# A change to a kernel

A Trainium2 kernel in Tile for eight cores. Each change is traced through the code before it is run; then its result is given, and at the end why.

## The inputs

From the reference program:

~~~python
kernel_name = 'mk_recurrent_d1_jaxref_r4_c27aff'
~~~

The reference program's inputs, by name, type and shape, before any split over the cores:

~~~text
L0_attn_hidden_states: bfloat16 [2, 2048, 1024]
L0_attn_w_qkv: bfloat16 [1536, 1024]
L0_attn_b_qkv: bfloat16 [1536]
L0_attn_w_dense: bfloat16 [1024, 1024]
L0_attn_b_dense: bfloat16 [1024]
L0_ffn_W: bfloat16 [1024, 1024]
L0_ffn_b: bfloat16 [1024]
L0_ffn_A: bfloat16 [1024, 32]
L0_ffn_Bmat: bfloat16 [32, 1024]
L0_ffn_LiMEs: bfloat16 [8, 32]
~~~

## The kernel

This version passes the check below.

~~~python
import numpy as np
import ml_dtypes
import concourse.tile as tile
import concourse.bass as bass
from concourse import mybir
A = mybir.AluOpType
F = mybir.ActivationFunctionType
BF = mybir.dt.bfloat16
F32 = mybir.dt.float32
PSUM = bass.MemoryType.PSUM
X = mybir.AxisListType.X
GROUPS = [list(range(8))]
S = 2048
CH = 256
def input_shard_spec():
    return {
        "L0_attn_w_qkv": (("core_b", "hbm"), None),
        "L0_attn_b_qkv": (("core_b", "hbm"),),
    }
def _consts():
    d = np.arange(0, 32, 2, dtype=np.float32) / 32
    inv = 1.0 / (np.float32(1000000.0) ** d)
    fr = np.outer(np.arange(S, dtype=np.float32), inv)
    emb = np.concatenate([fr, fr], -1).T
    cos = np.tile(np.cos(emb), (4, 1))
    sin = np.tile(np.sin(emb), (4, 1))
    eye = np.eye(128, dtype=np.float32)
    rot32 = np.zeros((32, 32), np.float32)
    for m in range(32):
        if m < 16:
            rot32[m + 16, m] = -1.0
        else:
            rot32[m - 16, m] = 1.0
    rot = np.kron(np.eye(4, dtype=np.float32), rot32)
    reps = []
    for g in range(2):
        r = np.zeros((128, 128), np.float32)
        p = np.zeros((128, 128), np.float32)
        r[32 * g : 32 * g + 32] = np.tile(np.eye(32, dtype=np.float32), (1, 4))
        p[32 * g : 32 * g + 32] = np.tile(rot32, (1, 4))
        reps += [r, p]
    mats = np.concatenate([eye, rot] + reps, 1)
    bf = ml_dtypes.bfloat16
    return mats.astype(bf), np.stack([cos, sin], 1).astype(bf)
def _segments(c):
    q0 = 2 * c
    whole = [(j, 0, 256, 0, False) for j in range(max(0, q0 - 6), q0)]
    segs = [(q0, 0, 128, 0, True), (q0, 128, 128, 0, False), (q0 + 1, 128, 128, 0, True)]
    if c < 4:
        return segs + whole
    j = q0 - 7
    segs.append((j, 0, 128, 0, False))
    segs += whole
    segs.append((j, 128, 128 if c in (5, 7) else 64, 64, False))
    segs.append((j - 1, 0, 64, 64, False))
    if c >= 6:
        segs.append((3, 0, 256, 64, False))
    return segs
def _slots(c):
    slots, cur, used = [], [], 0
    for kt, q, n, p0, tri in _segments(c):
        while n:
            take = min(n, 512 - used)
            cur.append((kt, q, take, p0, tri, used))
            used += take
            q += take
            n -= take
            if used == 512:
                slots.append((cur, used))
                cur, used = [], 0
    if cur:
        slots.append((cur, used))
    return slots
NORM2_SAFE = 1.5625
BIAS_SAFE = 0.5
PAIR_FROM = 5
MIN_FILL = 1.2
PE_SLOW = 1.24
class _Clock:
    def __init__(self):
        self.pe = self.act = self.dve = self.dma = 0.0
    def mm(self, cost, ready=0.0):
        self.pe = max(self.pe, ready) + cost * PE_SLOW
        return self.pe
    def on(self, eng, cost, ready):
        t = max(getattr(self, eng), ready + 0.1) + cost
        setattr(self, eng, t)
        return t
    def load(self, kb, transpose=False):
        self.dma += kb / 284.0 + 0.12 if transpose else kb / 322.0
        return self.dma + 1.0
class _Fill:
    def __init__(self, ck):
        self.q = []
        self.ck = ck
        self.late = []
        self.cur = None
        self.forced = False
        self.warm = None
        self.hook = lambda: None
    def add(self, gen, ready=0.0, key=0):
        e = [gen, ready, key]
        self.q.append(e)
        self.q.sort(key=lambda v: v[2])
        return e
    def step(self, e):
        try:
            e[1] = next(e[0]) or 0.0
        except StopIteration:
            self.q.remove(e)
    def pull(self, until):
        while self.ck.pe + 0.25 <= until:
            e = next((e for e in self.q if e[2] == 0 and e[1] <= self.ck.pe), None)
            if e is not None:
                self.step(e)
                continue
            e = self.cur
            if e not in self.q or e[1] > self.ck.pe:
                e = self.cur = next((e for e in self.q if e[1] <= self.ck.pe), None)
            if e is None:
                t = min((e[1] for e in self.q), default=1e9)
                if t + 0.25 > until:
                    return
                self.ck.pe = t
                continue
            self.step(e)
            self.hook()
    def drain(self, e):
        self.forced = True
        while e in self.q:
            if self.warm and e[1] > self.ck.pe + 0.4:
                self.warm(int((e[1] - self.ck.pe - 0.3) / 0.08))
            self.ck.pe = max(self.ck.pe, e[1])
            self.step(e)
            self.hook()
        self.forced = False
    def run_late(self, now):
        due = [v for v in self.late if v[0] <= now]
        self.late = [v for v in self.late if v[0] > now]
        for _, f in due:
            f()
def kernel(tc, ins, outs):
    nc = tc.nc
    x = ins["L0_attn_hidden_states"]
    wqkv, bqkv = ins["L0_attn_w_qkv"], ins["L0_attn_b_qkv"]
    wd, bd = ins["L0_attn_w_dense"], ins["L0_attn_b_dense"]
    W, b, Am, Bm, Li = (ins["L0_ffn_" + k] for k in ("W", "b", "A", "Bmat", "LiMEs"))
    out = outs[0]
    mats_np, cs_np = _consts()
    mats_d = nc.inline_tensor(mats_np, name="mats_c")
    cs_d = nc.inline_tensor(cs_np, name="cossin_c")
    pid = nc.sync.partition_id()
    bq_i = pid // 4
    ET = mybir.EngineType
    from contextlib import ExitStack
    with ExitStack() as st:
        P1 = st.enter_context(tc.tile_pool(name="p1", bufs=1))
        P2 = st.enter_context(tc.tile_pool(name="p2", bufs=2))
        P3 = st.enter_context(tc.tile_pool(name="p3", bufs=3))
        P4 = st.enter_context(tc.tile_pool(name="p4", bufs=4))
        PP = st.enter_context(tc.tile_pool(name="pp", bufs=3))
        PS = st.enter_context(tc.tile_pool(name="psnd", bufs=5))
        ps_s = st.enter_context(tc.tile_pool(name="ps_s", bufs=5, space=PSUM))
        ps_c = st.enter_context(tc.tile_pool(name="ps_c", bufs=1, space=PSUM))
        ps_m = st.enter_context(tc.tile_pool(name="ps_m", bufs=2, space=PSUM))
        st.enter_context(tc.manual_schedule(engines={ET.PE, ET.Activation, ET.SP, ET.DVE, ET.Pool}))
        mats = P1.tile([128, 768], BF, name="mats")
        eye, rot = mats[:, 0:128], mats[:, 128:256]
        neg = P1.tile([128, 33], BF, name="neg")
        rep = [(mats[:, 256 + 256 * g : 384 + 256 * g], mats[:, 384 + 256 * g : 512 + 256 * g]) for g in range(2)]
        wqT = P1.tile([128, 8, 384], BF, name="wqT")
        wkv = P1.tile([128, 8, 4, 32], BF, name="wkv")
        wrow = P1.tile([128, 384], BF, name="wrow")
        QT = [P1.tile([128, S], BF, name=f"QT{g}") for g in range(2)]
        KT = [P1.tile([128, S], BF, name=f"KT{g}") for g in range(2)]
        V = P1.tile([128, 16, 64], BF, name="V")
        xoT = P1.tile([128, 8, 512], BF, name="xoT")
        WT = P1.tile([128, 8, 1024], BF, name="WT")
        wdT = P1.tile([128, 8, 1024], BF, name="wdT")
        AW = P1.tile([128, 8, 40], BF, name="AW")
        LiT = P1.tile([32, 8], BF, name="LiT")
        LiS = P1.tile([8, 32], BF, name="LiS")
        Baug = P1.tile([128, 1024], BF, name="Baug")
        pick = P1.tile([128, 32], BF, name="pick")
        Vz = P1.tile([128, 8, 64], BF, name="Vz")
        onesz = P1.tile([128, 32], BF, name="onesz")
        rowsb = [P1.tile([128, 512], BF, name=f"rows{i}") for i in range(2)]
        b8 = P1.tile([1, 8], BF, name="b8")
        zpT = P1.tile([128, 512], BF, name="zpT")
        zT = P1.tile([32, 512], BF, name="zT")
        u_t = P1.tile([128, 8, 512], BF, name="u_t")
        xres = P1.tile([128, 8, 512], BF, name="xres")
        xo = [u_t[:, 2 * i : 2 * i + 2, :].rearrange("p a f -> p (a f)") for i in range(4)]
        ones = P1.tile([128, 128], BF, name="ones")
        tril = P1.tile([128, 128], BF, name="tril")
        mhalf = P1.tile([128, 4], F32, name="mhalf")
        rall = P1.tile([128, 16, 8], F32, name="rall")
        mxs = P1.tile([128, 8, 3], F32, name="mxs")
        mx = P1.tile([128, 3], F32, name="mx")
        bqr = P1.tile([1, 384], BF, name="bqr", tag="T")
        gr = P1.tile([128, 4], F32, name="gr")
        bnd = P1.tile([1, 1], F32, name="bnd")
        unsafe = P1.tile([1, 1], mybir.dt.int32, name="unsafe")
        UNITS = [(0, 256), (256, 256), (512, 512), (1024, 512), (1536, 512)]
        nu = len(UNITS)
        stb = [P1.tile([128, n // 128, 128], BF, name=f"stb{i}") for i, (r, n) in enumerate(UNITS)]
        cst = {}
        xt = {}
        ck = _Clock()
        ck.dma = 0.8
        at = {}
        fill = _Fill(ck)
        dq = []
        def dve_work(lead=1.0):
            while dq and ck.dve < ck.pe + lead and dq[0][0] <= max(ck.dve, ck.pe) + 0.1:
                dq.pop(0)[1]()
        fill.hook = dve_work
        def load_x(u):
            r0, n = UNITS[u]
            xt[u] = []
            for r in range(r0, r0 + n, 256):
                t_ = P4.tile([128, 2, 1024], BF, name="xt", tag="xt")
                nc.sync.dma_start(t_[:], x[bass.ds(bq_i, 1), r : r + 256, :].rearrange("o (n p) d -> p (o n) d", p=128))
                xt[u] += [t_[:, 0, :], t_[:, 1, :]]
                at["x", u, (r - r0) // 256] = ck.load(512)
        xTs = {}
        def load_xT(u):
            r0, n = UNITS[u]
            xTs[u] = P3.tile([128, 8, 512], BF, name="xT", tag="xT")[:, :, 0:n]
            nc.sync.dma_start_transpose(xTs[u], x[bass.ds(bq_i, 1), r0 : r0 + n, :].rearrange("o t d -> (o t) d"))
            at["xT", u] = ck.load(2 * n, True)
        def load_cs(u, eng):
            r0, n = UNITS[u]
            cst[u] = P2.tile([128, 2, 512], BF, name="cst", tag="cst")[:, :, 0:n]
            eng.dma_start(cst[u], cs_d[:, :, r0 : r0 + n])
            at["cs", u] = ck.load(n / 2)
        load_x(0)
        nc.sync.dma_start_transpose(wqT[:], wqkv[:, :])
        at["wq"] = ck.load(768, True)
        load_xT(0)
        nc.sync.dma_start(mats[:], mats_d[:, :])
        at["mats"] = ck.load(200)
        load_cs(0, nc.sync)
        bq2 = bqkv[:].rearrange("(o g c) -> o g c", o=1, g=2)
        nc.gpsimd.memset(ones[:], 1.0)
        nc.gpsimd.memset(mhalf[:], -0.5)
        nc.gpsimd.memset(neg[:], 0.0)
        nc.gpsimd.memset(neg[:, 0:2], -1.0)
        nc.gpsimd.memset(neg[:, 32:33], -1.0)
        nc.gpsimd.memset(wrow[:], 0.0)
        nc.scalar.dma_start(wrow[2:3, 0:256].rearrange("p (g c) -> p g c", g=2), bq2[:, :, 0:128])
        nc.scalar.dma_start(wrow[2:3, 256:384].rearrange("p (a g c) -> p a g c", a=2, g=2)[:, 0], bq2[:, :, 128:160])
        nc.scalar.dma_start(wrow[2:3, 256:384].rearrange("p (a g c) -> p a g c", a=2, g=2)[:, 1], bq2[:, :, 160:192])
        load_x(1)
        load_xT(1)
        nc.sync.dma_start(bqr[:], bqkv[:].unsqueeze(0))
        load_cs(1, nc.sync)
        load_x(2)
        load_xT(2)
        load_cs(2, nc.sync)
        load_x(3)
        load_xT(3)
        load_cs(3, nc.sync)
        for s_ in stb:
            nc.gpsimd.memset(s_[:], 0.0)
        nc.gpsimd.affine_select(tril[:], ones[:], [[1, 128]], A.is_ge, 0.0, base=0, channel_multiplier=-1)
        for r_ in rowsb:
            nc.gpsimd.memset(r_[:], 0.0)
        nc.gpsimd.memset(zpT[:], 0.0)
        nc.gpsimd.memset(zpT[32:33, :], 1.0)
        nc.gpsimd.memset(Baug[:], 0.0)
        nc.gpsimd.memset(pick[:], 0.0)
        nc.gpsimd.memset(pick[64:65, :], 1.0)
        nc.gpsimd.memset(Vz[0:64, :, :], 0.0)
        nc.gpsimd.memset(onesz[0:64, :], 0.0)
        nc.gpsimd.memset(onesz[64:128, :], 1.0)
        whi = P2.tile([128, 512], BF, name="whi", tag="raw")[0:33, 0:384]
        nc.gpsimd.memset(gr[:], 0.0)
        def proj_sums():
            wv4 = wqT[:].rearrange("p k (g c) -> p k g c", g=2)
            nc.gpsimd.tensor_copy(wkv[:, :, 0:2, :], wv4[:, :, :, 128:160])
            nc.gpsimd.tensor_copy(wkv[:, :, 2:4, :], wv4[:, :, :, 160:192])
            pws = ps_m.tile([128, 512], F32, name="pws", tag="m")
            for k in range(8):
                nc.tensor.matmul(pws[0:33, 0:256], lhsT=neg[:], rhs=wv4[:, k, :, 0:128], start=(k == 0), stop=False, skip_group_check=True)
            for k in range(8):
                nc.tensor.matmul(pws[0:33, 256:384], lhsT=neg[:], rhs=wkv[:, k, :, :].rearrange("p a c -> p (a c)"), start=False, stop=(k == 7), skip_group_check=True)
            ck.mm(1.5, at["wq"])
            nc.scalar.copy(whi[32:33, :], pws[32:33, 0:384])
            nc.scalar.copy(wrow[0:2, :], pws[0:2, 0:384])
            nc.vector.tensor_tensor(wrow[32:33, :], pws[32:33, 0:384], whi[32:33, :], op=A.subtract)
        def score_bound():
            pg = ps_m.tile([128, 4, 32], F32, name="pgram", tag="m")
            for k in range(8):
                for a in range(3):
                    for h in range(4):
                        w = wqT[:, k, 192 * a + 32 * h : 192 * a + 32 * h + 32] if a < 2 else wkv[:, k, h, :]
                        nc.tensor.matmul(pg[32 * h : 32 * h + 32, a, :], lhsT=w, rhs=w, start=(k == 0 and a == 0), stop=(k == 7 and a == 2),
                                         tile_position=(0, 32 * h), skip_group_check=True)
                ck.mm(0.06)
                if k < 7:
                    yield
            nc.vector.tensor_reduce(gr[:, 0:3], pg[:, 0:3, :], axis=X, op=A.add, apply_absolute_value=True)
            nc.vector.tensor_reduce(gr[0:1, 3:4], bqr[:], axis=X, op=A.max, apply_absolute_value=True)
            nc.vector.tensor_scalar(gr[0:1, 3:4], gr[0:1, 3:4], NORM2_SAFE / BIAS_SAFE, None, op0=A.mult)
            nc.vector.tensor_reduce(mx[:, 2:3], gr[:], axis=X, op=A.max)
            ck.on("dve", 0.5, ck.pe)
        def warm(n, pool=ps_c, tag="cd"):
            pw_ = pool.tile([128, 512], F32, name="warm", tag=tag)
            for _ in range(n):
                nc.tensor.matmul(pw_[:, 0:128], lhsT=ones[:], rhs=ones[:], start=True, stop=True)
        rstd = [P1.tile([128, n // 128], F32, name=f"rs{i}") for i, (r, n) in enumerate(UNITS)]
        rsb = [P1.tile([128, n // 128], BF, name=f"rsb{i}") for i, (r, n) in enumerate(UNITS)]
        def ln_stats(src, mv):
            stt = P3.tile([128, 2, 6], F32, name="stt", tag="stt")
            for k in range(2):
                nc.vector.bn_stats(stt[:, k, :], src[:, 512 * k : 512 * k + 512])
            nc.vector.bn_aggr(mv, stt[:])
        def stats(u):
            nt = UNITS[u][1] // 128
            E = nc.vector if u < 2 else nc.gpsimd
            mv = P3.tile([128, 4, 2], F32, name="mv", tag="mv")
            ve = P3.tile([128, 4], F32, name="ve", tag="ve")
            stt = {}
            def act_tile(i):
                nb = P3.tile([128, 1], F32, name="nb", tag="nb")
                jk = P2.tile([128, 1024], BF, name="jk", tag="xn")
                nc.scalar.activation(jk[:], xt[u][i], F.Copy, scale=-1.0 / 32768, accum_out=nb[:])
                nc.scalar.activation(jk[:], xt[u][i], F.Square, scale=1.0 / 32, bias=nb[:], accum_out=mv[:, i, 1:2])
                E.tensor_scalar(mv[:, i, 0:1], nb[:], -32.0, None, op0=A.mult)
                at["sa", u] = ck.on("act", 1.9, at["x", u, i // 2])
            def half(i, k):
                if k == 0 and 0 < u < 4 and max(ck.act, at["x", u, i // 2]) + 2.2 < max(ck.dve, at["x", u, i // 2]) + 1.3:
                    stt[i] = None
                    act_tile(i)
                elif k == 0:
                    stt[i] = P3.tile([128, 2, 6], F32, name="stt", tag="stt")
                if stt[i] is not None:
                    nc.vector.bn_stats(stt[i][:, k, :], xt[u][i][:, 512 * k : 512 * k + 512])
                    ck.on("dve", 0.61, at["x", u, i // 2])
                    if k == 1:
                        nc.vector.bn_aggr(mv[:, i, :], stt[i][:])
                        ck.dve += 0.2
                if i < nt - 1 or k == 0:
                    return
                s_, v = stb[u], ve[:, 0:nt]
                E.tensor_scalar(v, mv[:, 0:nt, 1], 1e-5, None, op0=A.add)
                nc.gpsimd.tensor_tensor(rstd[u][:], v, mhalf[:, 0:nt], op=A.pow)
                E.tensor_copy(s_[:, :, 0], mv[:, 0:nt, 0])
                E.tensor_copy(s_[:, :, 32], mv[:, 0:nt, 0])
                E.tensor_tensor(s_[:, :, 1], mv[:, 0:nt, 0], s_[:, :, 0], op=A.subtract)
                E.tensor_copy(rsb[u][:], rstd[u][:])
                E.tensor_tensor(s_[:, :, 2], v, rstd[u][:], op=A.mult)
                at["st", u] = max(ck.dve, at.get(("sa", u), 0.0)) + (1.5 if u < 2 else 2.3)
            for i in range(nt):
                for k in range(2):
                    dq.append((at["x", u, i // 2], lambda i=i, k=k: half(i, k)))
        def prep(u):
            r0, n = UNITS[u]
            nt = n // 128
            tok = slice(r0, r0 + n)
            first = u < 2
            fsm = n / 2400.0
            pst, ptag = (ps_s, "sc") if u == 0 else (ps_m, "m")
            def evac(o, i, ready, rate=1.0):
                ca, cd_ = 0.05 + n / 1200, 0.07 + rate * n / 960
                if max(ck.act, ready) + ca <= max(ck.dve, ready) + cd_:
                    nc.scalar.copy(o, i)
                    return ck.on("act", ca, ready)
                nc.vector.tensor_copy(o, i)
                return ck.on("dve", cd_, ready)
            def scaled(dst, src, ready):
                m = src.shape[0]
                if ck.act + 0.05 + n / 1200 < max(ck.dve, ready) + n / 1600:
                    raw = P2.tile([128, 512], BF, name="raw", tag="raw")[0:m, 0:n]
                    nc.scalar.copy(raw, src)
                    ready, src = ck.on("act", 0.05 + n / 1200, ready), raw
                    c1 = 0.07 + n / 1920
                else:
                    c1 = tt
                nc.vector.tensor_tensor(dst[:, 1, 0:n], src, sin[0:m, :], op=A.mult)
                nc.vector.tensor_tensor(dst[:, 0, 0:n], src, cos[0:m, :], op=A.mult)
                return ck.on("dve", 2 * c1, max(ready, tcr))
            tt = 0.07 + n / 960
            def have_stats():
                while ("st", u) not in at:
                    if fill.forced:
                        dq.pop(0)[1]()
                    else:
                        yield max(ck.pe + 0.5, at["x", u, nt // 2 - 1])
                yield max(at["st", u], at["mats"])
            late = u < 2
            cos = sin = rows = tcr = None
            def per_token():
                nonlocal cos, sin, rows, tcr
                pt = pst.tile([128, 2, 512], BF, name="pt", tag=ptag)
                for i in range(nt):
                    nc.tensor.transpose(pt[:, 0, 128 * i : 128 * i + 128], stb[u][:, i, :], eye)
                    nc.tensor.transpose(pt[:, 1, 128 * i : 128 * i + 128], rsb[u][:, i : i + 1].to_broadcast([128, 128]), eye)
                t = ck.mm(0.1 * nt)
                rows = rowsb[u % 2]
                rB = P2.tile([128, 512], BF, name="rB", tag="rB")
                crs = P2.tile([128, 2, 512], BF, name="crs", tag="crs")
                t = evac(rB[:, 0:n], pt[:, 1, 0:n], t, 0.5)
                evac(rows[0:33, 0:n], pt[0:33, 0, 0:n], t, 0.5)
                E = nc.vector if first else nc.gpsimd
                for a in range(2):
                    E.tensor_tensor(crs[:, a, 0:n], cst[u][:, a, :], rB[:, 0:n], op=A.mult)
                tcr = ck.on("dve", 0.14 + n / 960, t) if first else t + 2.4
                cos, sin = crs[:, 0, 0:n], crs[:, 1, 0:n]
            if not late:
                yield from have_stats()
                per_token()
            def gap():
                if u == 0 and dq and dq[0][0] < ck.dve + 0.3:
                    dq.pop(0)[1]()
            yield at["xT", u]
            pk = pst.tile([128, 512], F32, name="pk", tag=ptag)[:, 0:n]
            for k in range(8):
                nc.tensor.matmul(pk, lhsT=wkv[:, k, :, :].rearrange("p a c -> p (a c)"), rhs=xTs[u][:, k, :], start=(k == 0), stop=False)
                ck.mm(fsm)
                yield
            if late:
                yield from have_stats()
                per_token()
                gap()
            nc.tensor.matmul(pk, lhsT=wrow[:, 256:384], rhs=rows[:, 0:n], start=False, stop=True)
            t = ck.mm(fsm)
            tk = P2.tile([128, 2, 512], BF, name="tk", tag="tk")
            vT = P2.tile([128, 512], BF, name="vT", tag="vT")
            tvr = evac(vT[:, 0:n], pk, t)
            tkr = scaled(tk, pk, t)
            gap()
            yield
            pqs = {}
            def q_proj(g):
                pq = pst.tile([128, 512], F32, name="pq", tag=ptag)[:, 0:n]
                for k in range(8):
                    nc.tensor.matmul(pq, lhsT=wqT[:, k, 192 * g : 192 * g + 128], rhs=xTs[u][:, k, :], start=(k == 0), stop=False)
                    ck.mm(fsm)
                    yield
                nc.tensor.matmul(pq, lhsT=wrow[:, 128 * g : 128 * g + 128], rhs=rows[:, 0:n], start=False, stop=True)
                t = ck.mm(fsm)
                tq = P2.tile([128, 2, 512], BF, name="tq", tag="tq")
                pqs[g] = tq, scaled(tq, pq, t)
                if g == 0:
                    gap()
                yield
            kfree = {}
            def k_rep(g):
                pr = pst.tile([128, 512], F32, name="pr", tag=ptag)[:, 0:n]
                nc.tensor.matmul(pr, lhsT=rep[g][0], rhs=tk[:, 0, 0:n], start=True, stop=False)
                nc.tensor.matmul(pr, lhsT=rep[g][1], rhs=tk[:, 1, 0:n], start=False, stop=True)
                t = ck.mm(2 * fsm)
                at["k", u, g] = evac(KT[g][:, tok], pr, t)
            def q_rot(g):
                p2 = pst.tile([128, 512], F32, name="p2", tag=ptag)[:, 0:n]
                nc.tensor.matmul(p2, lhsT=rot, rhs=pqs[g][0][:, 1, 0:n], start=True, stop=True)
                t = ck.mm(fsm)
                nc.vector.tensor_tensor(QT[g][:, tok], p2, pqs[g][0][:, 0, 0:n], op=A.add)
                at["q", u, g] = ck.on("dve", tt, t)
            def v_tr():
                pv = pst.tile([128, 4, 128], BF, name="pv", tag=ptag)
                for i in range(nt):
                    nc.tensor.transpose(pv[:, i, :], vT[:, 128 * i : 128 * i + 128], eye)
                t = ck.mm(0.05 * nt)
                nc.vector.tensor_tensor(V[:, r0 // 128 : r0 // 128 + nt, :], pv[:, 0:nt, 64:128], rstd[u][:].unsqueeze(2).to_broadcast([128, nt, 64]), op=A.mult)
                ck.on("dve", 0.3, t)
                if r0 < 1024:
                    kt = slice(r0 // 128, r0 // 128 + nt)
                    nc.gpsimd.tensor_copy(Vz[64:128, kt, :], V[64:128, kt, :])
            yield from q_proj(0)
            yield from q_proj(1)
            yield max(tkr, pqs[0][1] - 0.8)
            k_rep(0)
            yield
            k_rep(1)
            yield pqs[0][1]
            q_rot(0)
            yield max(tvr, pqs[1][1] - 0.3)
            v_tr()
            yield pqs[1][1]
            q_rot(1)
        own = {}
        def own_stats(i):
            mv = P4.tile([128, 2], F32, name="mvo", tag="mvo")
            rs = P4.tile([128, 1], F32, name="rso", tag="rso")
            ln_stats(xo[i], mv[:])
            nc.gpsimd.tensor_scalar(rs[:], mv[:, 1:2], 1e-5, None, op0=A.add)
            nc.gpsimd.tensor_tensor(rs[:], rs[:], mhalf[:, 0:1], op=A.pow)
            own[i] = mv, rs
            ck.on("dve", 1.29, at["xo"])
        def own_apply(i):
            mv, rs = own[i]
            xn = P2.tile([128, 1024], BF, name="xn", tag="xn")
            nc.vector.tensor_scalar(xn[:], xo[i], mv[:, 0:1], rs[:], op0=A.subtract, op1=A.mult)
            nc.sync.dma_start_transpose(xoT[:, :, 128 * i : 128 * i + 128], xn[:])
            ck.on("dve", 0.46, at["xo"])
            ck.load(256, True)
        def load_own():
            for bb in range(2):
                for h in range(2):
                    src = x[bb, 1024 * h : 1024 * h + 1024, :].rearrange("(c s t) d -> s c t d", s=8, t=32)[bass.ds(pid, 1)]
                    nc.sync.dma_start(xo[2 * bb + h], src.rearrange("s c t d -> (s c) t d"))
                    at["xo"] = ck.load(256)
        def load_res():
            for bb in range(2):
                for o in range(2):
                    j = 32 * (2 * bb + o)
                    src = x[bb, :, 512 * o : 512 * o + 512].rearrange("(c s t) d -> s t c d", s=8, t=32)[bass.ds(pid, 1)]
                    nc.sync.dma_start(xres[j : j + 32, :, :], src.rearrange("s t c d -> (s t) c d"))
        def load_small():
            nc.sync.dma_start(AW[:, :, 0:32], Am[:, :].rearrange("(k p) r -> p k r", p=128))
            nc.sync.dma_start(LiS[:], Li[:, :])
            nc.sync.dma_start(Baug[0:32, :], Bm[:, :])
            nc.sync.dma_start(Baug[32:33, :], b[:].unsqueeze(0))
            nc.sync.dma_start(Baug[64:65, :], bd[:].unsqueeze(0))
            nc.sync.dma_start(b8[:], b[0:8].unsqueeze(0))
        def router():
            yield max(at["wd"], at["W"], at["small"]) + 2.0
            for i, t_ in enumerate((xTs[4][:, 0, 510:512], wdT[:, 7, 1022:1024], xTs[3][:, 0, 510:512])):
                nc.gpsimd.tensor_copy(mxs[:, i, 0:2], t_)
            nc.vector.tensor_copy(AW[:, :, 32:40], WT[:, :, 0:8])
            eyef = P1.tile([128, 128], F32, name="eyef")
            nc.gpsimd.tensor_copy(eyef[:], eye)
            onef = P1.tile([2, 128], F32, name="onef")
            nc.gpsimd.memset(onef[:], 1.0)
            pl = ps_m.tile([32, 8], BF, name="pl", tag="m")
            nc.tensor.transpose(pl[:], LiS[:], eye[0:8, 0:8])
            nc.vector.tensor_copy(LiT[:], pl[:])
            pz = ps_m.tile([32, 512], F32, name="pz", tag="m")
            for k in range(8):
                nc.tensor.matmul(pz[:], lhsT=AW[:, k, 0:32], rhs=xoT[:, k, :], start=(k == 0), stop=(k == 7))
                ck.mm(0.22)
                yield
            nc.vector.tensor_copy(zT[:], pz[:])
            xa = xoT[:].rearrange("p k (a two) -> p k a two", two=2)
            za = zT[:].rearrange("p (a two) -> p a two", two=2)
            hs = P1.tile([128, 2, 2, 8], F32, name="hs")
            yield ck.on("dve", 0.8, ck.pe) + 0.8
            fill.drain(bound[0])
            for u in range(2):
                ph = ps_m.tile([128, 16], F32, name="ph", tag="m")
                for k in range(8):
                    nc.tensor.matmul(ph[:, 0:8], lhsT=xa[:, k, 128 * u : 128 * u + 128, 1], rhs=AW[:, k, 32:40], start=(k == 0), stop=False)
                nc.tensor.matmul(ph[:, 0:8], lhsT=ones[0:1, :], rhs=b8[:], start=False, stop=True)
                nc.tensor.matmul(ph[:, 8:16], lhsT=za[:, 128 * u : 128 * u + 128, 1], rhs=LiT[:], start=True, stop=True)
                nc.vector.tensor_copy(hs[:, u, :, :].rearrange("p a e -> p (a e)"), ph[:])
                ck.mm(0.4)
                yield
            for a in range(2):
                nc.vector.tensor_reduce(mx[:, a : a + 1], hs[:, :, a, :], axis=mybir.AxisListType.XY, op=A.max, apply_absolute_value=True)
            with tc.collective(replica_groups=GROUPS, shared_outs=[mxs[:]], sems=1) as cc:
                (recv,) = cc.sems
                n = cc.remote_dma_broadcast_einops(mxs[:], mx[:], remote_sem=recv, repeat="R p f -> S p R f")
                cc.wait_inc(recv, n, acquire=[mxs[:]])
            yield max(ck.pe, ck.dve) + 5.5
            mg = P1.tile([128, 3], F32, name="mg")
            nc.vector.tensor_reduce(mg[:], mxs[:].rearrange("p r a -> p a r"), axis=X, op=A.max)
            pm = ps_m.tile([3, 128], F32, name="pm", tag="m")
            nc.tensor.transpose(pm[:], mg[:], eyef[:])
            m2 = P1.tile([3, 1], F32, name="m2")
            nc.vector.tensor_reduce(m2[:], pm[:], axis=X, op=A.max)
            nc.vector.tensor_scalar(m2[:], m2[:], 1e-6, None, op0=A.max)
            nc.gpsimd.dma_start(bnd[:], m2[2:3, :])
            nc.gpsimd.tensor_scalar(unsafe[:], bnd[:], NORM2_SAFE, None, op0=A.is_gt)
            r2 = P1.tile([2, 1], F32, name="r2")
            nc.vector.reciprocal(r2[:], m2[0:2, :])
            dg = P1.tile([2, 2], F32, name="dg")
            nc.vector.tensor_scalar(dg[:], eyef[0:2, 0:2], r2[:], 0.5, op0=A.mult, op1=A.mult)
            yield ck.on("dve", 0.8, ck.pe) + 2.0
            pb = ps_m.tile([128, 2], F32, name="pb", tag="m")
            nc.tensor.matmul(pb[:], lhsT=onef[:], rhs=dg[:], start=True, stop=True)
            sc2 = P1.tile([128, 2], F32, name="sc2")
            nc.vector.tensor_copy(sc2[:], pb[:])
            lg = P1.tile([128, 2, 8], F32, name="lg")
            nc.vector.tensor_scalar(lg[:], hs[:, :, 0, :], sc2[:, 0:1], None, op0=A.mult)
            nc.vector.scalar_tensor_tensor(lg[:], hs[:, :, 1, :], sc2[:, 1:2], lg[:], op0=A.mult, op1=A.add)
            m8 = P1.tile([128, 2, 8], F32, name="m8")
            sm = P1.tile([128, 2, 1], F32, name="sm")
            nc.vector.tensor_reduce(sm[:], lg[:], axis=X, op=A.max)
            nc.vector.tensor_tensor(lg[:], lg[:], sm[:].to_broadcast([128, 2, 8]), op=A.subtract)
            yield ck.on("dve", 0.8, ck.pe) + 0.8
            nc.scalar.activation(lg[:], lg[:], F.Exp)
            nc.vector.tensor_reduce(sm[:], lg[:], axis=X, op=A.add)
            nc.vector.reciprocal(sm[:], sm[:])
            nc.vector.tensor_tensor(lg[:], lg[:], sm[:].to_broadcast([128, 2, 8]), op=A.mult)
            for u in range(2):
                nc.vector.max(m8[:, u, :], lg[:, u, :])
            mk = P1.tile([128, 2, 8], F32, name="mk")
            nc.vector.tensor_tensor(mk[:], lg[:], m8[:, :, 1:2].to_broadcast([128, 2, 8]), op=A.subtract)
            yield ck.on("dve", 0.8, ck.pe) + 0.8
            nc.scalar.activation(mk[:], mk[:], F.Exp, scale=-2.0)
            nc.vector.tensor_scalar(mk[:], mk[:], 1.0, None, op0=A.add)
            nc.vector.reciprocal(mk[:], mk[:])
            nc.vector.tensor_tensor(mk[:], mk[:], lg[:], op=A.mult)
            nc.vector.tensor_reduce(sm[:], mk[:], axis=X, op=A.add)
            nc.vector.tensor_scalar(sm[:], sm[:], 1e-9, None, op0=A.add)
            nc.vector.reciprocal(sm[:], sm[:])
            wb = P1.tile([128, 2, 8], BF, name="wb")
            nc.vector.tensor_tensor(wb[:], mk[:], sm[:].to_broadcast([128, 2, 8]), op=A.mult)
            yield ck.on("dve", 0.8, ck.pe) + 2.0
            pw = ps_m.tile([8, 2, 128], BF, name="pw", tag="m")
            for u in range(2):
                nc.tensor.transpose(pw[:, u, :], wb[:, u, :], eye)
            wT = P1.tile([8, 256], BF, name="wT")
            nc.vector.tensor_scalar(wT[:], pw[:].rearrange("p u a -> p (u a)"), 0.5, None, op0=A.mult)
            yield ck.on("dve", 0.8, ck.pe) + 2.0
            pp = ps_m.tile([32, 256], F32, name="pp", tag="m")
            nc.tensor.matmul(pp[:], lhsT=LiS[:], rhs=wT[:], start=True, stop=True)
            nc.vector.tensor_tensor(zpT[0:32, :].rearrange("p (a two) -> p a two", two=2), za,
                                    pp[:].unsqueeze(2).to_broadcast([32, 256, 2]), op=A.mult)
            ck.on("dve", 0.6, ck.pe)
            routed.append(True)
            for c in range(8):
                if c in half:
                    gates[c] = fill.add(gate(c), ck.pe + 1.0, 100 + 10 * c)
                elif c not in started:
                    gates[c] = early[c]
                    early[c][2] = 100 + 10 * c
            fill.q.sort(key=lambda v: v[2])
        TILES4 = [(bb, o, 32 * (2 * bb + o), slice(512 * o, 512 * o + 512)) for bb in range(2) for o in range(2)]
        def gate(c):
            pg = ps_m.tile([128, 512], F32, name="pg", tag="m")
            ahead = not routed
            started.add(c)
            if c not in half:
                for k in range(8):
                    for bb, o, j, oc in TILES4:
                        tk_ = slice(256 * bb + 32 * c, 256 * bb + 32 * c + 32)
                        nc.tensor.matmul(pg[j : j + 32, :], lhsT=xoT[:, k, tk_], rhs=WT[:, k, oc], start=(k == 0), stop=(ahead and k == 7), tile_position=(0, j), skip_group_check=True)
                    ck.mm(0.22)
                    if k < 7:
                        yield
            if ahead:
                nc.vector.tensor_copy(u_t[:, c, :], pg[:])
                ck.on("dve", 0.6, ck.pe)
                half.add(c)
                if routed:
                    gates[c] = fill.add(gate(c), ck.dve, 100 + 10 * c)
                return
            for bb, o, j, oc in TILES4:
                tk_ = slice(256 * bb + 32 * c, 256 * bb + 32 * c + 32)
                nc.tensor.matmul(pg[j : j + 32, :], lhsT=zpT[:, tk_], rhs=Baug[:, oc], start=(c in half), stop=True, tile_position=(0, j), skip_group_check=True)
            ck.mm(0.22)
            t = ck.pe
            if c in half:
                nc.vector.tensor_tensor(pg[:], pg[:], u_t[:, c, :], op=A.add)
                t = ck.on("dve", 0.6, t)
            def act():
                th = P2.tile([128, 512], F32, name="th", tag="th")
                nc.scalar.activation(th[:], pg[:], F.Tanh, scale=0.5)
                e = ck.on("act", 0.48, t)
                def mul():
                    nc.vector.scalar_tensor_tensor(u_t[:, c, :], th[:], 1.0, pg[:], op0=A.add, op1=A.mult)
                    ck.on("dve", 0.6, e)
                fill.late.append((e, mul))
            fill.late.append((t, act))
        half, started, routed, early = set(), set(), [], {}
        def gates_ahead():
            for c in range(8):
                early[c] = fill.add(gate(c), max(at["W"], ck.dma) + 3.0, 119 + 0.1 * c)
        sends, recvs, gates, done = {}, {}, {}, set()
        def exchange(c, g=None):
            snd = sends[c] if g is None else sends[c, g]
            w = 64 if g is None else 32
            rcv = P4.tile([128, 8, w], BF, name="rcv", tag="rcv")
            with tc.collective(replica_groups=GROUPS, shared_outs=[rcv[:]], sems=1) as cc:
                (recv,) = cc.sems
                n = cc.remote_dma_broadcast_einops(rcv[:], snd[:].rearrange("p s w -> p (s w)"), remote_sem=recv, rearrange="R p (S c) -> S p R c")
                cc.wait_inc(recv, n, acquire=[rcv[:]])
            if g is None:
                recvs[c, 0], recvs[c, 1] = rcv[:, :, 0:32], rcv[:, :, 32:64]
            else:
                recvs[c, g] = rcv[:]
        def dense(pd, c, k, cols=slice(0, 512)):
            for bb, o, j, oc in TILES4:
                w = slice(oc.start + cols.start, oc.start + cols.stop)
                lhsT, rhs = (pick[:], Baug[:, w]) if k is None else (recvs[c, k % 2][:, 4 * bb + k // 2, :], wdT[:, k, w])
                nc.tensor.matmul(pd[j : j + 32, 0 : cols.stop - cols.start], lhsT=lhsT, rhs=rhs, start=(k is None), stop=(k == 7), tile_position=(0, j), skip_group_check=True)
            ck.mm(0.22 * (cols.stop - cols.start) / 512)
        def gated(c):
            while c not in gates:
                yield ck.pe + 2.0
            fill.drain(gates[c])
            while fill.late:
                fill.run_late(1e9)
        def store(c, og, cs_, eng):
            for bb, o, j, oc in TILES4:
                dst = out[bb, CH * c : CH * c + CH, 512 * o + cs_.start : 512 * o + cs_.stop].rearrange("(r t) d -> t r d", t=32)
                eng[o].dma_start(dst, og[j : j + 32, :, cs_])
        def finish(c):
            yield from gated(c)
            pd = ps_m.tile([128, 512], F32, name="pd", tag="m")
            for k in [None] + list(range(8)):
                dense(pd, c, k)
                if k != 7:
                    yield
            tf = P2.tile([128, 512], F32, name="tf", tag="tf")
            ot = P2.tile([128, 512], BF, name="ot", tag="ot")
            og = P3.tile([128, 8, 512], BF, name="og", tag="xT")
            nc.vector.scalar_tensor_tensor(tf[:], pd[:], 0.5, u_t[:, c, :], op0=A.mult, op1=A.mult)
            nc.gpsimd.tensor_tensor(ot[:], tf[:], xres[:, c, :], op=A.add)
            with tc.collective(replica_groups=GROUPS, shared_outs=[og[:]], sems=1) as cc:
                (recv,) = cc.sems
                n = cc.remote_dma_broadcast_einops(og[:], ot[:], remote_sem=recv, repeat="R p f -> S p R f")
                cc.wait_inc(recv, n, acquire=[og[:]])
            store(c, og, slice(0, 512), (nc.sync, nc.sync))
            done.add(c)
            ck.on("dve", 0.6, ck.pe)
        def finish_first(c):
            while not fill.forced and (len(fill.q) > 1 or fill.late):
                yield ck.pe + 0.5
            yield from gated(c)
            for cs_ in halves:
                pd = ps_m.tile([128, 512], F32, name="pd", tag="m")
                last_pd.append(pd)
                for k in (None, 0, 2, 4, 6):
                    dense(pd, c, k, cs_)
                    if k == 2:
                        yield
        def finish_last(c):
            tf = P2.tile([128, 512], F32, name="tf", tag="tf")
            ot = P2.tile([128, 512], BF, name="ot", tag="ot")
            og = P3.tile([128, 8, 512], BF, name="og", tag="xT")
            for pd, cs_ in zip(last_pd, halves):
                for k in (1, 3, 5, 7):
                    dense(pd, c, k, cs_)
            for pd, cs_ in zip(last_pd, halves):
                nc.vector.scalar_tensor_tensor(tf[:, cs_], pd[:, 0:256], 0.5, u_t[:, c, cs_], op0=A.mult, op1=A.mult)
                nc.vector.tensor_tensor(ot[:, cs_], tf[:, cs_], xres[:, c, cs_], op=A.add)
            with tc.collective(replica_groups=GROUPS, shared_outs=[og[:]], sems=2) as cc:
                ns = [cc.remote_dma_broadcast_einops(og[:, :, cs_], ot[:, cs_], remote_sem=sem, repeat="R p f -> S p R f")
                      for cs_, sem in zip(halves, cc.sems)]
                for cs_, sem, n in zip(halves, cc.sems, ns):
                    cc.wait_inc(sem, n, acquire=[og[:, :, cs_]])
            for cs_ in halves:
                store(c, og, cs_, (nc.sync, nc.scalar))
            done.add(c)
        last_pd, halves = [], [slice(256 * p, 256 * p + 256) for p in range(2)]
        steps = []
        for c in range(8):
            for g in range(2):
                sl = _slots(c)
                for si, (pieces, w) in enumerate(sl):
                    steps.append((c, g, si, len(sl), pieces, w))
        N = len(steps)
        Pt, cds = {}, {}
        def qk(s):
            c, g, si, ns, pieces, w = steps[s]
            scs = [ps_s.tile([128, 512], F32, name="sc", tag="sc") for _ in range(4)]
            for kt, q, n, p0, tri, col in pieces:
                for h in range(4):
                    r = slice(32 * h, 32 * h + 32)
                    nc.tensor.matmul(scs[h][:, col : col + n], lhsT=KT[g][r, 128 * kt : 128 * kt + 128],
                                     rhs=QT[g][r, CH * c + q : CH * c + q + n], start=True, stop=True, tile_position=(32 * h, 0))
            return scs
        def ex(s, scs):
            c, g, si, ns, pieces, w = steps[s]
            P = PP.tile([128, 4, 512], BF, name="P", tag="P")
            for h in range(4):
                nc.scalar.activation(P[:, h, 0:w], scs[h][:, 0:w], F.Exp, scale=1.0 / 32)
            for kt, q, n, p0, tri, col in pieces:
                if tri and c < 4:
                    nc.gpsimd.affine_select(P[:, :, col : col + n], P[:, :, col : col + n], [[0, 4], [1, n]], A.is_ge, 0.0, base=0, channel_multiplier=-1)
            Pt[s] = P
        def mask(s):
            c, g, si, ns, pieces, w = steps[s]
            for kt, q, n, p0, tri, col in pieces:
                if tri and c >= 4:
                    d = Pt[s][:, :, col : col + n]
                    nc.vector.tensor_tensor(d, d, tril[:].unsqueeze(1).to_broadcast([128, 4, n]), op=A.mult)
                    ck.on("dve", 0.34, 0.0)
        def paired(s):
            c, g, si, ns, pieces, w = steps[s]
            return c >= PAIR_FROM and len(pieces) == 2 and all(p[2] == 256 and p[3] == 0 for p in pieces)
        sums = {}
        def den(s):
            c, g, si, ns, pieces, w = steps[s]
            for h in range(4):
                nc.tensor.matmul(cds[c, g][32 * h : 32 * h + 32, 256:512], lhsT=ones[:, 0:32], rhs=sums[s][:, h, :], start=False, stop=False,
                                 tile_position=(0, 32 * h), skip_group_check=True)
            ck.mm(0.11)
        def pv(s):
            c, g, si, ns, pieces, w = steps[s]
            if paired(s):
                sums[s] = P4.tile([128, 4, 256], BF, name="sm", tag="sm")
                nc.vector.tensor_tensor(sums[s][:], Pt[s][:, :, 0:256], Pt[s][:, :, 256:512], op=A.add)
                ck.on("dve", 0.6, 0.0)
            if si == 0:
                cds[c, g] = ps_c.tile([128, 512], F32, name="cd", tag="cd")
            cd = cds[c, g]
            for pi, (kt, q, n, p0, tri, col) in enumerate(pieces):
                first = si == 0 and pi == 0
                last = si == ns - 1 and pi == len(pieces) - 1
                for which in range(1 if paired(s) else 2):
                    for h in range(4):
                        v_, o_ = (Vz, onesz) if p0 else (V, ones)
                        lhsT = v_[:, kt, 32 * g : 32 * g + 32] if which == 0 else o_[:, 0:32]
                        nc.tensor.matmul(cd[32 * h : 32 * h + 32, 256 * which + q : 256 * which + q + n], lhsT=lhsT,
                                         rhs=Pt[s][:, h, col : col + n], start=(first and which == 0), stop=(last and which == 1),
                                         tile_position=(0, 32 * h), skip_group_check=True)
            ck.mm(0.09 + w * (1 if paired(s) else 2) / 2400)
            if s and paired(s - 1):
                den(s - 1)
            if si == ns - 1:
                ck.on("dve", 1.3, ck.pe)
                if c == 7:
                    sends[c, g] = PS.tile([128, 8, 32], BF, name="snd", tag="snd")
                    dst = sends[c, g][:]
                else:
                    if g == 0:
                        sends[c] = PS.tile([128, 8, 64], BF, name="snd", tag="snd")
                    dst = sends[c][:, :, 32 * g : 32 * g + 32]
                T = P1.tile([128, 256], F32, name="T", tag="T")
                R = rall[:, 2 * c + g, :]
                RT = P1.tile([128, 256], F32, name="RT", tag="RT")
                nc.vector.transpose(T[:], cd[:, 256:512])
                nc.vector.reciprocal(R, T[:].rearrange("p (b j) -> p b j", j=32)[:, :, 0])
                nc.vector.transpose(RT[:].rearrange("p (b j) -> p b j", j=32), R.unsqueeze(2).to_broadcast([128, 8, 32]))
                nc.vector.tensor_tensor(dst, cd[:, 0:256].rearrange("p (s t) -> p s t", t=32), RT[:].rearrange("p (s t) -> p s t", t=32), op=A.mult)
        need, bound = {}, []
        ck.pe = ck.act = 4.0
        warm(75)
        stats(0)
        while dq:
            dq.pop(0)[1]()
        proj_sums()
        stats(1)
        stats(2)
        fill.warm = lambda n: warm(n, ps_c, "cd")
        fill.hook = lambda: None
        fill.drain(fill.add(prep(0)))
        fill.hook = dve_work
        fill.warm = lambda n: warm(n, ps_s, "sc")
        dve_work()
        need[1] = fill.add(prep(1), 0.0, 1)
        need[2] = fill.add(prep(2), 0.0, 2)
        def mid_loads():
            load_own()
            nc.sync.dma_start_transpose(WT[:], W[:, :])
            at["W"] = ck.load(2048, True)
            load_x(4)
            load_xT(4)
            load_cs(4, nc.sync)
            load_small()
            at["small"] = ck.load(300)
        def late_loads():
            nc.sync.dma_start_transpose(wdT[:], wd[:, :])
            at["wd"] = ck.load(2048, True)
            load_res()
            ck.load(1024)
        def own_all():
            def last():
                own_apply(3)
                gates_ahead()
                late_loads()
                fill.add(router(), at["wd"], 0)
            for k, i in ((0, 0), (0, 1), (1, 0), (0, 2), (1, 1), (0, 3), (1, 2)):
                dq.append((max(at["xo"], 40.0), lambda k=k, i=i: (own_stats, own_apply)[k](i)))
            dq.append((max(at["xo"], 40.0), last))
        pend = []
        def launch(ready):
            t, c, g = pend.pop(0)
            if c < 7:
                exchange(c)
                fill.add(finish(c), ready, 105 + 10 * c)
            else:
                exchange(c, g)
                if g == 0:
                    fill.add(finish_first(c), ready, 200)
                else:
                    while fill.q:
                        fill.drain(fill.q[0])
                        fill.run_late(1e9)
                    warm(40, ps_s, "sc")
        scs = qk(0)
        qe = ck.mm(0.3, at["q", 0, 0])
        for s in range(N + 1):
            if s == 8:
                fill.warm = None
            if s == 1:
                stats(3)
                need[3] = fill.add(prep(3), 0.0, 3)
                bound.append(fill.add(score_bound(), 0.0, 4))
                mid_loads()
                own_all()
                stats(4)
                need[4] = fill.add(prep(4), 0.0, 118)
            w = steps[s][5] if s < N else 0
            if s < N:
                ex(s, scs)
                t2 = ck.on("act", 3 * (0.05 + w / 1200), qe)
                ck.on("act", 0.05 + w / 1200, 0.0)
            fill.run_late(ck.act)
            if s >= 1:
                mask(s - 1)
            def pv_step():
                pv(s - 1)
                c, g, si, ns, _, _ = steps[s - 1]
                if si == ns - 1 and (g == 1 or c == 7):
                    pend.append((ck.dve, c, g))
            lag = s >= 1 and s + 1 < N and steps[s - 1][2] == 0
            if s >= 1 and not lag:
                pv_step()
            while pend and "wd" in at and pend[0][0] <= ck.pe + 0.5 and ck.pe > at["wd"] + 2.0 and pend[0][1] - len(done) < 4:
                launch(max(pend[0][0], ck.pe) + 4.0)
            dve_work()
            if s + 1 < N:
                for u in range(1, nu):
                    if UNITS[u][0] < CH * steps[s + 1][0] + CH and u in need:
                        fill.drain(need[u])
                wp = steps[s - 1][5] / 1200 * PE_SLOW + 0.1 if lag else 0.0
                fill.pull(max(t2 - 0.1 - wp, ck.pe + MIN_FILL))
                if lag:
                    pv_step()
                scs = qk(s + 1)
                qe = ck.mm(0.04 + steps[s + 1][5] / 2400, t2 + 0.1)
            dve_work()
        while fill.q or pend:
            if pend:
                launch(pend[0][0] + 4.0)
            while fill.q:
                fill.drain(fill.q[0])
                fill.run_late(1e9)
        finish_last(7)
        def redo(c):
            snd = PS.tile([128, 8, 64], BF, name="snd", tag="snd")
            for g in range(2):
                for i in range(2):
                    qt = 2 * c + i
                    L = 128 * qt + 128
                    ctx = P2.tile([128, 512], BF, name="ctx", tag="ot")
                    for h in range(4):
                        r = slice(32 * h, 32 * h + 32)
                        sx = P3.tile([128, 2048], F32, name="sx", tag="xT")
                        P = PP.tile([128, 2048], BF, name="Pm", tag="P")
                        PT = P4.tile([128, 16, 128], BF, name="PT", tag="xt")
                        st_ = P2.tile([128, 4], F32, name="st_", tag="st_")
                        nc.gpsimd.memset(sx[:, 0:L], -3e38)
                        for k0 in range(0, L, 512):
                            n = min(512, L - k0)
                            ps = ps_s.tile([128, 512], F32, name="scm", tag="sc")
                            nc.tensor.matmul(ps[:, 0:n], lhsT=QT[g][r, 128 * qt : 128 * qt + 128], rhs=KT[g][r, k0 : k0 + n],
                                             start=True, stop=True, tile_position=(32 * h, 0))
                            for half in range(2):
                                qb = 2 * qt + half
                                hp = slice(64 * half, 64 * half + 64)
                                for kb in range(k0 // 64, (k0 + n) // 64):
                                    if kb <= qb and (qb - kb < 16 or (kb + 1) % 8 == 0):
                                        nc.vector.tensor_copy(sx[hp, 64 * kb : 64 * kb + 64], ps[hp, 64 * kb - k0 : 64 * kb - k0 + 64])
                        dg_ = sx[:, L - 128 : L]
                        nc.gpsimd.affine_select(dg_, dg_, [[-1, 128]], A.is_ge, -3e38, base=0, channel_multiplier=1)
                        nc.vector.tensor_reduce(st_[:, 0:1], sx[:, 0:L], axis=X, op=A.max)
                        nc.vector.tensor_scalar(st_[:, 1:2], st_[:, 0:1], -1.0 / 32, None, op0=A.mult)
                        nc.scalar.activation(P[:, 0:L], sx[:, 0:L], F.Exp, scale=1.0 / 32, bias=st_[:, 1:2])
                        nc.vector.tensor_reduce(st_[:, 2:3], P[:, 0:L], axis=X, op=A.add)
                        nc.vector.reciprocal(st_[:, 3:4], st_[:, 2:3])
                        cx = ps_c.tile([128, 512], F32, name="cx", tag="cd")
                        for kt in range(qt + 1):
                            ptm = ps_m.tile([128, 128], BF, name="ptm", tag="m")
                            nc.tensor.transpose(ptm[:], P[:, 128 * kt : 128 * kt + 128], eye)
                            nc.scalar.copy(PT[:, kt, :], ptm[:])
                        for kt in range(qt + 1):
                            nc.tensor.matmul(cx[:, 0:32], lhsT=PT[:, kt, :], rhs=V[:, kt, 32 * g : 32 * g + 32], start=(kt == 0), stop=(kt == qt))
                        nc.vector.tensor_scalar(ctx[:, r], cx[:, 0:32], st_[:, 3:4], None, op0=A.mult)
                    pc = ps_m.tile([128, 128], BF, name="pc", tag="m")
                    nc.tensor.transpose(pc[:], ctx[:, 0:128], eye)
                    nc.vector.tensor_copy(snd[:, 4 * i : 4 * i + 4, 32 * g : 32 * g + 32], pc[:].rearrange("p (s t) -> p s t", t=32))
            sends[c] = snd
            exchange(c)
            for _ in finish(c):
                pass
        flag = nc.values_load(unsafe[:], min_val=0, max_val=1)
        with tc.If(flag > 0):
            for c in range(8):
                redo(c)
~~~

## The check

Each version is built for the chip and then run in the instruction-level simulator with its race detector on. The run must end, and the outputs must be finite and agree with the reference within bounds. A version can fail by a data race, a semaphore race, a deadlock, NaN or inf, wrong values, a read of memory that it has not written, or a refusal by the build. The simulator fills memory that was never written with NaN and refuses most reads of bytes that still belong to an earlier tile. Tile gives a tile its slot at its first write; tiles of one tag take their slots in the order in which the code first writes them, while other ready work may be reordered; a deadlock over slots is found when the kernel is built.

## Change 1, to the kernel above

~~~diff
--- before.py
+++ after.py
@@ -389,7 +389,7 @@
                     else:
                         yield max(ck.pe + 0.5, at["x", u, nt // 2 - 1])
                 yield max(at["st", u], at["mats"])
-            late = u < 2
+            late = u<3
             cos = sin = rows = tcr = None
             def per_token():
                 nonlocal cos, sin, rows, tcr
~~~

### Trace

1. There is one hunk, in `prep(u)`: `late = u < 2` becomes `late = u<3`. Only unit 2 (rows 512..1023, n = 512) changes. Its `have_stats()` and `per_token()` move from before the eight `pk` matmuls to after them. The places touched are tag "m" (2 PSUM slots), `rowsb[0]`, `rB`, `crs`, `cst` and the order of the PE stream. `first = u < 2` is unchanged, so `crs` is still written by gpsimd.

2. Are the names still set before their first read? The `pk` loop reads `wkv` and `xTs[2]`. `rows`, `cos`, `sin` and `tcr` are first used by the `wrow[:, 256:384]` matmul and by `scaled`, both after `if late: ... per_token()`. `gap()` does nothing for u = 2. Nothing is read early, and every operand keeps its shape.

3. Accumulation: `pk` is opened by `start=(k == 0)`, then the transposes write `pt`, then the wrow matmul closes `pk`. The Trainium skill says `first_mm` clears bits only in its own 2 KiB bank. `pt` is [128,2,512] bf16 = 2048 bytes, one bank of its own. The sum in `pk` survives.

4. Slots: `pk` and `pt` are now live together, which fills both slots of "m". Can another generator hold an "m" tile when `pt` is first written? That would close a cycle, since `pk` is released only after the rows that come from `pt`. The candidates are `prep(1)`, `prep(3)`, `prep(4)` and `score_bound`. The `_Clock` arithmetic decides.

5. Loads give xT1 = 12.67, x2 = 14.66 and 16.25, xT2 = 19.97, x3 from 22.36. Running `prep(0)` ends at pe ≈ 13.9, dve ≈ 14.7, and `dve_work` then sets st1 ≈ 16.2. At s = 0 `pull(15.66)` picks `prep(1)` by its key. It spends the window on its eight `pk` matmuls (pe 14.46 to 15.52) and never gives way to `prep(2)`.

6. At s = 1, `steps[2][0]` is 1, so `256 < 512` drains `need[1]`. `drain` steps only that generator, so its `pk` and `pt` have both slots. It ends at pe ≈ 20.8. Its hook finishes `stats(2)` on the way: st2 ≈ 24.45 enters `at`.

7. The pull of the same trip runs to ≈ 22.04. `prep(2)` yields 19.97, already past, and becomes `cur`. Four `pk` matmuls of 0.265 reach pe ≈ 21.90. Bare yields keep it `cur`, and no key 0 entry exists yet. At s = 2 the other four run, from ≈ 22.72 to ≈ 23.78, below the limit 23.92.

8. At s = 3 pe is ≈ 24.60. `have_stats` finds `("st", 2)` and yields 24.454, which is already past, so `cur` does not change and `per_token` follows. `prep(1)` is finished; `prep(3)`, `prep(4)` and `score_bound` have not begun. `pt` gets the second slot and `pk` closes in the same step. The margin is about 0.15 units. Had it been missed, `score_bound` could have opened `pg`; this computation does not reach that.

9. Does later interleaving harm `tq`, `tk` or `crs` (2 slots each)? The Q projection has one matmul by the end of s = 3 and six by the end of s = 4. At s = 5 `steps[6][0]` = 2, so `need[2]` is drained alone. `prep(3)` starts after unit 2 has issued all its reads. `crs` of unit 2 reuses the slot of unit 0, whose readers were issued.

10. DMA order: `load_cs(2)` waits for the `cst` of unit 0, and xT2 is queued before it. The new first PE work of unit 2 needs only xT2, `wkv` and a slot. `load_cs(4)` waits for the `crs` of unit 2, which needs `pt` and the statistics of unit 2, neither of them behind `load_cs(4)`. No cycle forms.

11. `rowsb[0]`: unit 0 read it in `prep(0)`, and unit 2 rewrites it later through tracked evacuations. Partitions 0..32 are written over all 512 columns and the rest keep the memset zero. The values equal those of the earlier order.

12. Forecast: the arithmetic and the dependencies stay the same, and the riskiest new access is the first write of `pt` with `pk` open. It is closed by `yield max(at["st", u], at["mats"])` giving 24.454 against pe 24.60, with `prep(1)` already drained. The remaining doubt is the narrow margin of the hand computation. A pass is expected.

Verdict before the run: it passes the check (chance of passing: 88 in 100).

### Result

The version deadlocked.

~~~text
concourse.bass_interp.DeadlockException: Deadlock detected!
Tile T_652 (needed by I-654, InstStreamTranspose from kernel.py::818) is waiting for a slot of tag 'T' (without tag= or offset=, a tile's tag is its name) of pool 'p1' (bufs=1); all of that tag's slots are held by bqr_158.
Tile cd_691 (needed by I-692, InstMatmult from kernel.py::800) is waiting for a slot of tag 'cd' (without tag= or offset=, a tile's tag is its name) of pool 'ps_c' (bufs=1); all of that tag's slots are held by cd_626.
Tile cst_514 (needed by I-515, InstDMACopy from kernel.py::235) is waiting for a slot of tag 'cst' (without tag= or offset=, a tile's tag is its name) of pool 'p2' (bufs=2); all of that tag's slots are held by cst_197, cst_205.
If the tiles on a line above must be live at the same time, raise bufs= for their tag or give some of them another tag.
Core 0, ins I-516, InstDMACopy from kernel.py::513 deadlocked waiting for instruction I-515, InstDMACopy from kernel.py::235 to start in instruction I-516
Core 0, ins I-517, InstDMACopy from kernel.py::514 deadlocked waiting for instruction I-516, InstDMACopy from kernel.py::513 to start in instruction I-517
Core 0, ins I-518, InstDMACopy from kernel.py::515 deadlocked waiting for instruction I-517, InstDMACopy from kernel.py::514 to start in instruction I-518
Core 0, ins I-519, InstDMACopy from kernel.py::516 deadlocked waiting for instruction I-518, InstDMACopy from kernel.py::515 to start in instruction I-519
Core 0, ins I-520, InstDMACopy from kernel.py::517 deadlocked waiting for instruction I-519, InstDMACopy from kernel.py::516 to start in instruction I-520
Core 0, ins I-521, InstDMACopy from kernel.py::518 deadlocked waiting for instruction I-520, InstDMACopy from kernel.py::517 to start in instruction I-521
Core 0, ins I-655, InstReciprocal from kernel.py::819 deadlocked waiting for instruction I-654, InstStreamTranspose from kernel.py::818 to complete in instruction I-655
[cut]
~~~

## Trying a fix

T_652, first written by the transpose I-654 in pv(0), waits for the one slot of tag 'T', held by bqr_158. score_bound is the last reader of bqr, on the same in-order DVE. Before the change prep(2) yielded about 24.45 for its statistics, so the pull of trip s = 1 ran score_bound before the lagged pv(0). With late = u<3, prep(2) is ready at 19.97 and fills that pull with pk matmuls; the bqr read follows I-654. cd_691 waits for cd_626, which that DVE work must release, and cst_514 likely waits for the unit 2 rows behind PE's stop; the list is cut. While bqr shares the one slot of tag 'T' and is read on the same in-order DVE, a repair must put that read before I-654. Draining score_bound in that trip also keeps pg away from unit 2's open pk; a separate bqr tag would not.

~~~diff
--- before.py
+++ after.py
@@ -912,4 +912,6 @@
                         fill.drain(need[u])
                 wp = steps[s - 1][5] / 1200 * PE_SLOW + 0.1 if lag else 0.0
+                if s == 1:
+                    fill.drain(bound[0])
                 fill.pull(max(t2 - 0.1 - wp, ck.pe + MIN_FILL))
                 if lag:
~~~

At s = 1 need[1] is already drained, so pg finds a free slot of tag 'm', and the bqr read enters DVE before I-654's transpose. The later drain in router finds nothing left. About 0.6 units move from prep(2)'s first window to score_bound, so per_token of unit 2 comes slightly later, with prep(3) still held by its later statistics. No space is added. The remaining risk is a shifted order that exposes another slot cycle. Chance of passing: 87 in 100.

The patched version passed the check.

The pass confirms that the wait on tag `T` can be met once `score_bound` is drained before `pv(0)`; the patched version was not run on a chip. The patch cures the fault and keeps `late = u<3`. The try is wrong that about 0.6 units leave `prep(2)`'s first window. The drain stands before the call of `fill.pull`, whose limit in this trip is `ck.pe + MIN_FILL`, so the limit moves with `ck.pe`. By the clock model the window starts and ends about 0.6 later and keeps its 1.2 units. Moving only the `bqr` reduce ahead of `pv(0)` would order less. No run tested that, a separate tag, or the `pg` hazard.

## Why change 1 failed

Under `manual_schedule` each engine listed in `engines=`, here all five, keeps the order of emission. A tile that shares a one-buffer tag can be written only after the last read of the tile before it, so that read must not stand behind the write on the same engine.

Before the change nothing in the code enforced this. It rested on the yield for unit 2's statistics: `prep(3)` was not ready either, so `score_bound` got the pull, and 8 × 0.06 × 1.24, about 0.6, let it end near 21.4, inside the limit 22.04.

On a chip. The build stops while the instructions are being ordered, so no program exists and nothing reaches a chip.

The trace in hindsight. Steps 7 and 8 had the decisive fact and read it the wrong way. The only question asked about `score_bound` was whether `pg` could take a slot of tag "m", so its absence looked like a relief. What had to finish in the pull of s = 1 was not asked.

No step visited `bqr = P1.tile([1, 384], BF, name="bqr", tag="T")` or the `T` tile in `pv`. `_slots(0)` gives 384 columns, one slot, so step 0 is already the last of its group and `pv(0)` writes `T` right after that pull. Step 1 had narrowed the search: its list of places touched names the order of the PE stream and leaves out the order of the Vector stream and tag `T`.

Step 10's "No cycle forms" covered the `cst` and `crs` waits. It took `pt` as reachable without checking that PE and the Vector queue keep moving. Step 12 weighed the narrow margin for `pt`, which was not the deciding place. The patched version no longer leaves the order of `score_bound` and `pv(0)` to the clock model.

To carry over. When a change shifts when a generator yields in a manually ordered kernel, list the tiles that reuse a slot of a shared tag; a tag with one buffer leaves the least room. For each, check that no remaining use of the tile that holds the slot stands behind the new tile's first write, either on the same engine or through waits on other engines.
